# Column sums of the attention values: running row totals kept on GpSimd and finished by four fp32 matmuls per layer

A Trainium2 kernel in raw Bass, reviewed for correctness before it was run.

## The reference

~~~python
import numpy as np
import jax
import jax.numpy as jnp
def _softmax(x, axis=-1):
    return jax.nn.softmax(x, axis=axis)
def _gelu(x):
    return jax.nn.gelu(x, approximate=True)
def _silu(x):
    return jax.nn.silu(x)
def _sigmoid(x):
    return jax.nn.sigmoid(x)
def _layernorm(x, axis=-1, eps=1e-05):
    m = jnp.mean(x, axis=axis, keepdims=True)
    v = jnp.var(x, axis=axis, keepdims=True)
    return (x - m) / jnp.sqrt(v + eps)
def _scatter_add(tgt, idx, src, axis=0):
    return tgt.at[idx].add(src)
def _segment_sum(src, seg, n):
    return jax.ops.segment_sum(src, seg, n)
kernel_name = 'mk_adj_preln_d2_adj_r2_a67b18'
def setup_inputs(seed: int=0):
    np.random.seed(seed)
    _w = jnp.asarray
    def _rec_inputs():
        import jax
        import jax.numpy as jnp
        _gk = jax.random.key(seed)
        x = -4.645e-05 + 0.05002 * jax.random.normal(jax.random.fold_in(_gk, 1), (4096, 128), jnp.float32)
        _w = (1.0 + jnp.arange(4096, dtype=jnp.float32)) ** (-0.5)
        _w = _w / _w.mean()
        _pij = jnp.clip(0.00390625 * _w[:, None] * _w[None, :], 0.0, 1.0)
        _a = jax.random.uniform(jax.random.fold_in(_gk, 2), (4096, 4096)) < _pij
        _af = _a.astype(jnp.float32)
        _af = _af / jnp.maximum(_af.sum(-1, keepdims=True), 1.0)
        adj = _af
        return (x, adj)
    x, adj = _rec_inputs()
    def _L0_gnn_setup():
        import jax, jax.numpy as jnp
        import numpy as np
        EPS = 1e-07
        MAX_TANH = 1.0 - 1e-06
        def _norm(v):
            return jnp.maximum(jnp.linalg.norm(v, axis=-1, keepdims=True), EPS)
        def log_map_zero(y):
            n = _norm(y)
            return jnp.arctanh(jnp.clip(n, 0.0, MAX_TANH)) * y / n
        def exp_map_zero(v):
            n = _norm(v)
            return jnp.tanh(n) * v / n
        def h_add(x, y):
            xy = jnp.sum(x * y, axis=-1, keepdims=True)
            x2 = jnp.sum(x * x, axis=-1, keepdims=True)
            y2 = jnp.sum(y * y, axis=-1, keepdims=True)
            num = (1.0 + 2.0 * xy + y2) * x + (1.0 - x2) * y
            den = 1.0 + 2.0 * xy + x2 * y2
            return num / jnp.maximum(den, EPS)
        def h_mul(x, W):
            return exp_map_zero(log_map_zero(x) @ W)
        key = jax.random.key(seed)
        k1, k2, k3, k4 = jax.random.split(key, 4)
        N, F_IN, F_OUT = (4096, 128, 128)
        x = 0.05 * jax.random.normal(k1, (N, F_IN), dtype=jnp.float32)
        a = (jax.random.uniform(k2, (N, N)) < 0.01).astype(jnp.float32)
        adj = a / jnp.maximum(a.sum(axis=1, keepdims=True), 1.0)
        lim_e = np.sqrt(6.0 / (F_IN + F_IN)) * np.sqrt(2.0)
        lim_l = np.sqrt(6.0 / (2 * F_IN + F_OUT)) * np.sqrt(2.0)
        embed = jax.random.uniform(k3, (F_IN, F_IN), minval=-lim_e, maxval=lim_e, dtype=jnp.float32)
        layer = jax.random.uniform(k4, (2 * F_IN, F_OUT), minval=-lim_l, maxval=lim_l, dtype=jnp.float32)
        embed_bias = jnp.zeros((F_IN,), dtype=jnp.float32)
        layer_bias = jnp.zeros((F_OUT,), dtype=jnp.float32)
        return {'x': x, 'adj': adj, 'embed': embed, 'layer': layer, 'embed_bias': embed_bias, 'layer_bias': layer_bias}
    _L0_gnn_all = _L0_gnn_setup()
    _L0_gnn_in = {k: v for k, v in _L0_gnn_all.items() if k in ('embed', 'layer', 'embed_bias', 'layer_bias')}
    del _L0_gnn_all
    def _L1_gnn_setup():
        import jax, jax.numpy as jnp
        import numpy as np
        N = 4096
        F = 128
        AVG_DEGREE = 32
        NEG_INF = -1000000000.0
        LEAKY_ALPHA = 0.3
        EPS = 1e-12
        def _agnn(x, a, beta):
            x_norm = x / jnp.clip(jnp.linalg.norm(x, axis=-1, keepdims=True), EPS, None)
            scores = beta[0] * (x_norm @ x_norm.T)
            scores = jnp.where(a > 0, scores, NEG_INF)
            attn = jax.nn.softmax(scores, axis=-1)
            return attn @ x
        def _leaky(h):
            return jnp.where(h > 0, h, LEAKY_ALPHA * h)
        key = jax.random.key(seed)
        k1, k2 = jax.random.split(key)
        x = jax.random.normal(k1, (N, F), dtype=jnp.float32)
        a = (jax.random.uniform(k2, (N, N)) < AVG_DEGREE / N).astype(jnp.float32)
        a = jnp.maximum(a, jnp.eye(N, dtype=jnp.float32))
        beta1 = jnp.ones((1,), dtype=jnp.float32)
        beta2 = jnp.ones((1,), dtype=jnp.float32)
        return {'x': x, 'a': a, 'beta1': beta1, 'beta2': beta2}
    _L1_gnn_all = _L1_gnn_setup()
    _L1_gnn_in = {k: v for k, v in _L1_gnn_all.items() if k in ('beta1', 'beta2')}
    del _L1_gnn_all
    return {'x': x, 'adj': adj, 'L0_gnn_embed': _L0_gnn_in['embed'], 'L0_gnn_layer': _L0_gnn_in['layer'], 'L0_gnn_embed_bias': _L0_gnn_in['embed_bias'], 'L0_gnn_layer_bias': _L0_gnn_in['layer_bias'], 'L1_gnn_beta1': _L1_gnn_in['beta1'], 'L1_gnn_beta2': _L1_gnn_in['beta2']}
def reference(x, adj, L0_gnn_embed, L0_gnn_layer, L0_gnn_embed_bias, L0_gnn_layer_bias, L1_gnn_beta1, L1_gnn_beta2):
    import jax
    import jax.numpy as jnp
    def _L0_gnn_ref(x, adj, embed, layer, embed_bias, layer_bias):
        import jax, jax.numpy as jnp
        import numpy as np
        EPS = 1e-07
        MAX_TANH = 1.0 - 1e-06
        def _norm(v):
            return jnp.maximum(jnp.linalg.norm(v, axis=-1, keepdims=True), EPS)
        def log_map_zero(y):
            n = _norm(y)
            return jnp.arctanh(jnp.clip(n, 0.0, MAX_TANH)) * y / n
        def exp_map_zero(v):
            n = _norm(v)
            return jnp.tanh(n) * v / n
        def h_add(x, y):
            xy = jnp.sum(x * y, axis=-1, keepdims=True)
            x2 = jnp.sum(x * x, axis=-1, keepdims=True)
            y2 = jnp.sum(y * y, axis=-1, keepdims=True)
            num = (1.0 + 2.0 * xy + y2) * x + (1.0 - x2) * y
            den = 1.0 + 2.0 * xy + x2 * y2
            return num / jnp.maximum(den, EPS)
        def h_mul(x, W):
            return exp_map_zero(log_map_zero(x) @ W)
        h = h_mul(x, embed)
        h = h_add(h, embed_bias[None, :])
        neigh = exp_map_zero(adj @ log_map_zero(h))
        out = h_mul(jnp.concatenate((x, neigh), axis=1), layer)
        out = h_add(out, layer_bias[None, :])
        return out
    def _L1_gnn_ref(x, a, beta1, beta2):
        import jax, jax.numpy as jnp
        import numpy as np
        N = 4096
        F = 128
        AVG_DEGREE = 32
        NEG_INF = -1000000000.0
        LEAKY_ALPHA = 0.3
        EPS = 1e-12
        def _agnn(x, a, beta):
            x_norm = x / jnp.clip(jnp.linalg.norm(x, axis=-1, keepdims=True), EPS, None)
            scores = beta[0] * (x_norm @ x_norm.T)
            scores = jnp.where(a > 0, scores, NEG_INF)
            attn = jax.nn.softmax(scores, axis=-1)
            return attn @ x
        def _leaky(h):
            return jnp.where(h > 0, h, LEAKY_ALPHA * h)
        h = _leaky(_agnn(x, a, beta1))
        h = _leaky(_agnn(h, a, beta2))
        return h
    h = jnp.maximum(_layernorm(x, axis=-1), 0.0)
    x = x + _L0_gnn_ref(h, adj, L0_gnn_embed, L0_gnn_layer, L0_gnn_embed_bias, L0_gnn_layer_bias)
    h = jnp.maximum(_layernorm(x, axis=-1), 0.0)
    x = x + _L1_gnn_ref(h, adj, L1_gnn_beta1, L1_gnn_beta2)
    return x
_drawn_inputs = setup_inputs
def setup_inputs(seed=0):
    import zlib
    import numpy as np
    out = dict(_drawn_inputs(seed))
    spreads = {'L0_gnn_embed_bias': (0.0, 0.1), 'L0_gnn_layer_bias': (0.0, 0.1)}
    factors = {}
    for name, (base, spread) in spreads.items():
        noise = np.random.default_rng([zlib.crc32(name.encode()), seed]).standard_normal(out[name].shape)
        drawn = base * np.exp(spread * noise) if base else spread * noise
        out[name] = jnp.asarray(drawn.astype(out[name].dtype))
    for name, factor in factors.items():
        out[name] = (out[name] * factor).astype(out[name].dtype)
    return out
~~~

## The kernel before

This version passed the check below.

Parts that the change does not touch are left out, as marked.

~~~python
import numpy as np
import concourse.bass as bass
import concourse.mybir as mybir
from collections import namedtuple
from contextlib import ExitStack
def build(nc, x, adj, adj_t, embed, layer, embed_bias, layer_bias, beta1, beta2, out):
    f32, f16, b16, i32 = mybir.dt.float32, mybir.dt.float16, mybir.dt.bfloat16, mybir.dt.int32
    ACT, ALU, AX = mybir.ActivationFunctionType, mybir.AluOpType, mybir.AxisListType
    ts, ds = bass.ts, bass.ds
    N, F = out.shape
    P = 128
    NB = N // P
    CH = 512
    CB = CH // P
    NC = N // CH
    TB = 4
    NT = NB // TB
    SB = 2
    NS = NB // SB
    ER = 2
    LAG = 4
    AW = 2 * F + 1
    XP = 4
    EPS, MAX_TANH, LN_EPS, NORM_EPS, LEAK = 1e-7, 1.0 - 1e-6, 1e-5, 1e-12, 0.3
    TINY = 1e-30
    FS = 256.0
    P_LOG = 15 * float(np.log(2.0))
    BETA_MAX = 4.0
    SERIES = 0.25
    PW = F + 1
    HB = 2
    HW = HB * CH
    AR = 6
    WR = 3
    MR = 2
    VR = 4
    TINY_SUM = 2.0 ** -105
    QP = 32
    ctx = ExitStack()
    with ctx:
        def sb(name, shape, dt=f32):
            return ctx.enter_context(nc.sbuf_tensor(name, shape, dt))
        def sem(name):
            return ctx.enter_context(nc.semaphore(name))
# ... lines 45 to 68 left out
        WORD_LO, WORD_HI = 0, 1
# ... lines 70 to 83 left out
        w1 = sb("w1", [F, 2 * F])
        w2 = sb("w2", [F, F])
        sums_parts = w1[:, 0:F].bitcast(b16)[:, 0:PW]
        eb = sb("eb", [P, F])
        lb = sb("lb", [P, F])
        bsq = sb("bsq", [P, F])
        y2 = sb("y2", [P, 2])
        beta = sb("beta", [P, 2])
        beta_abs = sb("beta_abs", [P, 2])
        beta_top = sb("beta_top", [P, 1])
        beta_big = sb("beta_big", [P, 1], i32)
        beta_scale = sb("beta_scale", [P, 2])
        beta_bias = sb("beta_bias", [P, 2])
        beta_sign = sb("beta_sign", [P, 2])
        beta_nsign = sb("beta_nsign", [P, 2])
        p_log = sb("p_log", [P, 1])
        sums_all = col_sums[:, 0, 0:PW]
        sums_left = col_sums[:, 1, 0:PW]
        tiny = sb("tiny", [P, P], b16)
        fin = sb("fin", [P, 2, 4, CB])
        ident = sb("ident", [P, P])
        ones = sb("ones", [P, P])
        ht_sb = src0_all[:, 0:2 * N].bitcast(f32)
        web = sb("web", [F, 1])
        ones_h = sb("ones_h", [P, P], f16)
        small = sb("small", [P, 16, NB])
        hh = sb("hh", [P, NB])
        zero = sb("zero", [P, CB])
# ... lines 112 to 117 left out
        s_ps = ctx.enter_context(nc.psum_tensor("s_ps", [P, 2, SB * CH], f32))
        acc_ps = ctx.enter_context(nc.psum_tensor("acc_ps", [P, CB, 512], f32))
# ... lines 120 to 189 left out
        hi_made = sem("hi_made")
        lo_made = sem("lo_made")
        own_made = sem("own_made")
        own_added = sem("own_added")
        mir_turned = sem("mir_turned")
        mir_made = sem("mir_made")
        mir_added = sem("mir_added")
        flushed = sem("flushed")
        row_summed = sem("row_summed")
        sums_copied = sem("sums_copied")
        sums_split = sem("sums_split")
        total_made = sem("total_made")
        inverse_made = sem("inverse_made")
        averaged = sem("averaged")
        leaked = sem("leaked")
        squared = sem("squared")
        row_step = sem("row_step")
        scale_made = sem("scale_made")
        src_hi = sem("src_hi")
# ... lines 209 to 228 left out
        for la in range(2):
            for a in range(NC):
                rows_of.append(Row(la, a, len(half), len(half) + 2 * (NC - a) - 1))
                for b in range(a, NC):
# ... lines 233 to 236 left out
                    for h in range(2):
                        off = off_count[0] if b > a else None
                        off_count[0] += b > a
                        half.append(Half(la, a, b, h, len(half), off, off // 2 if b > a else None, la * NC + a,
                                         own_tile, own_tile + 1))
        NH = len(half)
        LAYER = NH // 2
        NP = NC * (NC - 1) // 2
        row_ending = {r.last: i for i, r in enumerate(rows_of)}
        LAST_CHUNK_AT = 12
        turned_at = {LAST_CHUNK_AT: (0, NC - 1), **{rows_of[a].last + (11 if a == 5 else 10): (1, a) for a in range(NC)}}
        columns_before = {n: sum(m < n for m in turned_at) for n in turned_at}
        SUMS_AT = 2 * NC - 1
        SUMS_AT_OF = {4: (0, 1), 5: (2,), 6: (3,), 7: (4,), 8: (5,), 14: (6,), SUMS_AT: (7,)}
        def tile_wait(eng, q):
            eng.wait_ge(tile_in[q % AR], 16 * (NC + q // AR + 1))
        def at(n):
            return half[n] if 0 <= n < NH else None
        def blocks(r):
            return range(r * CB, (r + 1) * CB)
        def c_last(c):
            return isinstance(c, int) and c == NC - 1
        PAUSES = 12
        ASKS_CHUNK = 5
        ASKS_ROWS = (3, 1)
        block = ctx.enter_context(nc.Block())
        @block.sync
        def _(sp):
# ... lines 265 to 300 left out
            with sp.If(sp.value_load(beta_big[0:1, 0:1]) == 0):
                pair_tiles()
            with sp.Else():
                all_tiles()
        @block.gpsimd
        def _(pool):
            pool.memset(ident[:, :], 0.0).then_inc(consts_made, 1)
            pool.memset(ones[:, :], 1.0).then_inc(consts_made, 1)
            pool.memset(ones_h[:, :], 1.0).then_inc(consts_made, 1)
            pool.memset(p_log[:, :], P_LOG).then_inc(consts_made, 1)
            pool.memset(tiny[:, :], TINY_SUM).then_inc(consts_made, 1)
            pool.wait_ge(consts_made, 5)
            pool.affine_select(out=ident[:, :], in_=ident[:, :], compare_op=ALU.not_equal, fill=1.0,
                               base=0, pattern=[[-1, P]], channel_multiplier=1).then_inc(consts_made, 1)
            pool.wait_ge(consts_made, 6)
            pool.memset(tiny[ds(QP, QP), :], 0.0).then_inc(consts_made, 1)
            pool.wait_ge(consts_made, 7)
            pool.wait_ge(h1_done, NC)
            pool.memset(src[0][:, :, 2 * F:AW], FS).then_inc(consts_made, 1)
            pool.wait_ge(xn_ready[0], NC)
            pool.wait_ge(agg_tiles, NC * NT)
            pool.memset(src[1][:, :, 2 * F:AW], FS).then_inc(consts_made, 1)
            pool.wait_ge(flags, 1)
            with pool.If(pool.value_load(beta_big[0:1, 0:1]) != 0):
                for la in range(2):
                    if la == 0:
                        pool.wait_ge(xt_lo[0], NC)
                    else:
                        pool.wait_ge(pl_done[0], NC * NS)
                        pool.wait_ge(ph_done[0], NC * NS)
                    pool.dma_start(adj_rows, adj_v[0, :, :]).then_inc(rows_in[la], 16)
                    with pool.Fori(1, NB) as b:
                        pool.wait_ge(rows_used[la], b)
                        pool.dma_start(adj_rows, adj_v[ds(b, 1), :, :].rearrange("o p j -> p (o j)"))\
                            .then_inc(rows_in[la], 16)
            with pool.Fori(0, NC) as c:
                pool.wait_ge(out_ready, c + 1)
                pool.dma_start(out_v[:, ds(c * CB, CB), :], x_sb[:, ds(c * CB, CB), :]).then_inc(stored, 16)
            pool.wait_ge(stored, 16 * NC)
        @block.tensor
        def _(pe):
            pe.wait_ge(consts_made, 6)
            pe.wait_ge(embed_in, 16 * 2)
            def h_transposes(r):
# ... lines 345 to 383 left out
            def aggregate(c, parity, prev, prev2):
                agg = acc_ps[:, parity, :]
                for k in range(NT):
# ... lines 387 to 389 left out
                    for b in range(TB):
                        jb = k * TB + b
                        if not prev:
                            pe.wait_ge(v_ready, jb + 1)
                        last = nc.tensor.matmul(agg, v_sb[:, jb, :], ring[:, k, b, :],
                                                start=jb == 0, stop=jb == NB - 1)
# ... lines 396 to 400 left out
                    if prev2 and k == 3:
                        pe.wait_ge(xn_ready[0], c - 1)
                        transposes(0, xt_ps)
            aggregate(0, 0, False, False)
# ... lines 405 to 408 left out
            def column_sums(la, blocks, ps):
                for jb in blocks:
                    last = nc.tensor.matmul(ps, ones_h[:, :], src[la][:, jb, :],
                                            start=jb == blocks[0], stop=jb == blocks[-1])
                last.then_inc(sums_done[la], 1)
            EARLY, LATE = range(NB - CB), range(NB - CB, NB)
            def last_products():
                pe.wait_ge(at_ready, NC)
                layer_product(w_last_ps)
            def before_last_columns():
                pe.wait_ge(xn_ready[0], NC - 1)
                transposes(0, xt_before_ps)
            HI, LO = 0, 1
            TAIL = (2, 1)
            PAIRS = ((HI, HI), (HI, LO), (LO, HI))
# ... lines 424 to 450 left out
            def row_maxima(la):
# ... lines 452 to 461 left out
                pe.wait_ge(neg_ready[la], 1)
                nc.tensor.transpose(s_ps[0:NB, 1, 0:P], ext[:, :], ident[:, :]).then_inc(neg_done[la], 1)
                pe.wait_ge(neg_ready[la], 2)
            def chunk(la, c, first):
# ... lines 466 to 477 left out
                elif la == 0:
                    pe.wait_ge(xn_ready[1], c)
                    transposes(1, slot_ps)
                for t in range(TAIL[la]):
# ... lines 482 to 486 left out
            def shifted_attention(la):
                if la == 0:
                    last_products()
                    before_last_columns()
                    column_sums(0, EARLY, early_ps)
                    pe.wait_ge(xn_ready[0], NC)
                    transposes(0, slot_ps)
                    pe.wait_ge(xt_lo[0], NC)
                else:
                    pe.wait_ge(xt_lo[1], NC)
                row_maxima(la)
                chunk(la, 0, True)
                with pe.Fori(1, NC) as c:
                    chunk(la, c, False)
                for t in range(TAIL[la], LAG):
                    weighted_sum(la, NC - 1, NS - LAG + t)
                if la == 0:
                    pe.wait_ge(consts_made, 9)
                    pe.wait_ge(acc_out[0], NC)
                    column_sums(1, EARLY, early_ps)
                    pe.wait_ge(xn_ready[1], NC)
                    transposes(1, slot_ps)
            def turn_block(x, i):
                u, ib = i // CB, i % CB
                ins = nc.tensor.transpose(turn_ps[:, ib, ts(u, P)], words[x.n % WR][:, ds(u * CH + ib * P, P)],
                                          ident[:, :])
                if i == HB * CB - 1:
# ... lines 514 to 534 left out
            def mirrored_sum(x):
                pe.wait_ge(mir_made, x.off + 1)
                wait(pe, flushed, x.pair)
                if x.off == 0:
                    pe.wait_ge(w_read, NC)
                w = halves(turned[x.off % MR])
                for u in range(HB):
                    for ib in range(CB):
                        col, q = ds(ib * HB * P + u * P, P), x.a * CB + ib
                        o = ds(u * PW, PW)
                        nc.tensor.matmul(mir_ps[:, x.h, o], w[:, WORD_HI, col], src[x.la][:, q, F:AW],
                                         start=ib == 0, stop=False)
                        nc.tensor.matmul(mir_ps[:, x.h, ds(u * PW, F)], w[:, WORD_HI, col], src[x.la][:, q, 0:F],
                                         start=False, stop=False)
                        last = nc.tensor.matmul(mir_ps[:, x.h, o], w[:, WORD_LO, col], src[x.la][:, q, F:AW],
                                                start=False, stop=ib == CB - 1)
                last.then_inc(mir_added, 1)
            def own_sum(x):
                r = rows_of[x.row]
                pe.wait_ge(own_made, x.n + 1)
                if x.n == LAYER:
                    pe.wait_ge(consts_made, 9)
                if x.n == r.first:
                    wait(pe, total_made, x.row)
                if x.n % LAYER == SUMS_AT - 2:
                    pe.wait_ge(sums_copied, x.la + 1)
                w = halves(values[x.n % VR])
                for u in range(HB):
                    for ib in range(CB):
                        col, q = ds(u * CH + ib * P, P), x.b * CB + x.h * HB + u
                        opens = x.n == r.first and u == 0 and ib % 2 == 0
                        nc.tensor.matmul(own_ps[:, ib // 2, ds(ib % 2 * PW, PW)], w[:, WORD_HI, col],
                                         src[x.la][:, q, F:AW], start=opens, stop=False, skip_group_check=True)
                        nc.tensor.matmul(own_ps[:, ib // 2, ds(ib % 2 * PW, F)], w[:, WORD_HI, col],
                                         src[x.la][:, q, 0:F], start=False, stop=False, skip_group_check=True)
                        last = nc.tensor.matmul(own_ps[:, ib // 2, ds(ib % 2 * PW, PW)], w[:, WORD_LO, col],
                                                src[x.la][:, q, F:AW], start=False, stop=False,
                                                skip_group_check=True)
                last.then_inc(own_added, 1)
                if x.n == r.last:
                    pe.wait_ge(sums_split, 4 * x.la + 4)
                    for ib in range(CB):
                        last = nc.tensor.matmul(own_ps[:, ib // 2, ds(ib % 2 * PW, PW)], tiny[:, :], sums_parts,
                                                start=False, stop=True, skip_group_check=True)
                    last.then_inc(row_summed, 1)
            def rows_summed(la, c):
                for jb in range(c * CB, (c + 1) * CB):
                    nc.tensor.matmul(sums_all_ps, ones_h[:, :], src[la][:, jb, F:AW],
                                     start=False, stop=False, skip_group_check=True)
                    last = nc.tensor.matmul(sums_all_ps[:, 0:F], ones_h[:, :], src[la][:, jb, 0:F],
                                            start=False, stop=jb == NB - 1, skip_group_check=True)
                if c == NC - 1:
                    last.then_inc(sums_done[la], 1)
            def columns_turned(n):
                la, c = turned_at[n]
                rows = rows_n[c % 2] if la else t3
                pe.wait_ge(xn_ready[la], c + 1)
                pe.wait_ge(raised, n + 1)
                for b in range(CB):
                    last = nc.tensor.transpose(columns_ps[:, ts(b, P)], rows[:, b, :], ident[:, :])
                last.then_inc(xt_done[la], 1)
            def pairs():
                for n in range(NH + 4):
                    if n == 1:
                        last_products()
                    if at(n):
                        pair_scores(at(n))
                    done, fresh = at(n - 3), at(n - 1)
                    if done and done.off is not None:
                        mirrored_sum(done)
                    if done:
                        own_sum(done)
                    if n % LAYER in SUMS_AT_OF and n < NH:
                        for c in SUMS_AT_OF[n % LAYER]:
                            rows_summed(n // LAYER, c)
                    if n == 1:
                        before_last_columns()
                    if n in turned_at:
                        columns_turned(n)
                    if fresh and fresh.off is not None:
                        turns(fresh)
            pe.wait_ge(flags, 1)
            pe.wait_ge(w_read, NC - 1)
            pe.wait_ge(xt_lo[0], NC - 2)
            pe.wait_ge(consts_made, 8)
            with pe.If(pe.value_load(beta_big[0:1, 0:1]) == 0):
                pairs()
            with pe.Else():
                for la in range(2):
                    pe.wait_ge(consts_made, 8 + la)
                    shifted_attention(la)
        @block.scalar
        def _(act):
            act.dma_start(w1[:, 0:F], embed).then_inc(embed_in, 16)
            act.dma_start(eb[:, :], embed_bias.rearrange("(a f) -> a f", a=1).to_broadcast([P, F]))\
                .then_inc(embed_in, 16)
            for dst, s in ((w1[:, F:2 * F], layer[0:F, :]), (w2[:, :], layer[F:2 * F, :]),
                           (lb[:, :], layer_bias.rearrange("(a f) -> a f", a=1).to_broadcast([P, F])),
                           (beta[:, 0:1], beta1.rearrange("(a f) -> a f", a=1).to_broadcast([P, 1])),
                           (beta[:, 1:2], beta2.rearrange("(a f) -> a f", a=1).to_broadcast([P, 1]))):
# ... lines 635 to 645 left out
            def g_out(r):
                act.wait_ge(g_done, r + 1)
                for b in range(CB):
                    q = r * CB + b
                    nc.scalar.activation(h1_sb[:, q, :], g_ps[r % 2][:, b, :], ACT.Square,
                                         accum_out=small[:, 10, q:q + 1])
                nc.scalar.activation(scr_a[:, ts(r, CB), :], g_ps[r % 2], ACT.Copy).then_inc(g_copied, 1)
            def h1_out(r):
                act.wait_ge(h1_done, r + 1)
                if r == 0:
                    act.wait_ge(g_copied, NC)
                nc.scalar.activation(h1_sb[:, ts(r, CB), :], h1_ps[r % 4], ACT.Copy).then_inc(h1_copied, 1)
            for r in range(NC):
                act.wait_ge(ht_done, r + 1)
# ... lines 660 to 671 left out
            def split_columns(la, c, ps):
                act.wait_ge(xt_done[la], c + 1)
                nc.scalar.activation(xt[la][:, 0, ds(c * CH, CH)], ps, ACT.Copy).then_inc(xt_hi[la], 1)
            def gnn_chunk(c, parity, first):
                act.wait_ge(agg_tiles, c * NT + NT)
# ... lines 677 to 680 left out
                nc.scalar.activation(at_sq, acc_ps[:, parity, :], ACT.Square)
                nc.scalar.activation(at_sb, acc_ps[:, parity, :], ACT.Copy).then_inc(at_ready, 1)
                on(ACT.Tanh, sm(5, CB), sm(4, CB))
                if c_last(c):
# ... lines 685 to 710 left out
            def chunk_rows(c):
# ... lines 712 to 716 left out
                for b in range(CB):
                    last = nc.scalar.activation(t3[:, b, :], t2[:, b, :], ACT.Copy, scale=small[:, 9, b:b + 1])
                last.then_inc(xn_ready[0], 1)
                nc.scalar.activation(src[0][:, ds(c * CB, CB), F:2 * F], t2[:, :, :], ACT.Copy, scale=FS)\
                    .then_inc(told, 1)
# ... lines 722 to 725 left out
            def last_chunk(pause):
# ... lines 727 to 730 left out
                nc.scalar.activation(at_sq, acc_ps[:, 1, :], ACT.Square)
                nc.scalar.activation(at_sb, acc_ps[:, 1, :], ACT.Copy).then_inc(at_ready, 1)
                pause(-1)
                pause(0)
# ... lines 735 to 766 left out
            def sums_leave(la, c):
                act.wait_ge(pv_done[la], c * NS + NS)
                nc.scalar.activation(sums_in, acc_ps[:, :, 0:PW], ACT.Copy).then_inc(acc_out[la], 1)
            def ask_of(la, c, n):
                act.wait_ge(asked, c * ASKS_ROWS[la] + (asks_la[la] + n + 1))
# ... lines 772 to 785 left out
            def normalised(c):
                ask_of(0, c, 2)
                for b in range(CB):
                    last = nc.scalar.activation(t3[:, b, :], t1[:, b, :], ACT.Copy, scale=small[:, 1, b:b + 1])
                last.then_inc(xn_ready[1], 1)
            def column_sums_leave(la, part, ps):
                act.wait_ge(sums_done[la], part + 1)
                nc.scalar.activation(col_sums[:, part, :], ps, ACT.Copy).then_inc(sums_out[la], 1)
            def chunk(la, c, first):
                for t in range(NS):
# ... lines 796 to 831 left out
            def raise_scores(x):
                act.wait_ge(scored, x.n + 1)
                wait(act, own_added, x.n + 1 - VR)
                nc.scalar.activation(values[x.n % VR], score_ps, ACT.Exp, bias=beta_bias[:, x.la:x.la + 1],
                                     scale=beta_scale[:, x.la:x.la + 1]).then_inc(raised, 1)
            def high_halves(x):
                act.wait_ge(raised, x.n + 1)
                wait(act, own_made, x.n + 1 - WR)
                old = at(x.n - WR)
                if old and old.off is not None:
                    act.wait_ge(mir_turned, old.off + 1)
                nc.scalar.activation(halves(words[x.n % WR])[:, WORD_HI, :], values[x.n % VR], ACT.Copy)\
                    .then_inc(hi_made, 1)
            def first_flush(x):
# ... lines 846 to 848 left out
                nc.scalar.activation(mirror_sums[:, ds(x.b * CB, CB), :].rearrange("p (k b) w -> p k (b w)", k=2),
                                     mir_ps, ACT.Copy).then_inc(flushed, 1)
            def first_total(i):
                act.wait_ge(row_summed, i + 1)
                wait(act, inverse_made, i)
                nc.scalar.activation(sums_in.rearrange("p (k b) w -> p k (b w)", k=2), own_ps, ACT.Copy)\
                    .then_inc(total_made, 1)
            def row_averages(i):
                act.wait_ge(inverse_made, i + 1)
                for b in range(CB):
                    last = nc.scalar.activation(rows_x[i % 2][:, b, :], sums_in[:, b, 0:F], ACT.Copy,
                                                scale=fin[:, i % 2, 0, b:b + 1])
                last.then_inc(averaged, 1)
            def row_squares(i):
                act.wait_ge(leaked, i + 1)
                wait(act, xt_done[1], i - 1)
                for b in range(CB):
                    last = nc.scalar.activation(rows_n[i % 2][:, b, :], rows_x[i % 2][:, b, :], ACT.Square,
                                                accum_out=fin[:, i % 2, 1, b:b + 1])
                last.then_inc(squared, 1)
                nc.scalar.activation(src[1][:, ds(i * CB, CB), F:2 * F], rows_x[i % 2], ACT.Copy, scale=FS)\
                    .then_inc(src_hi, 1)
            def row_normalised(i):
                act.wait_ge(scale_made, i + 1)
                for b in range(CB):
                    last = nc.scalar.activation(rows_n[i % 2][:, b, :], rows_x[i % 2][:, b, :], ACT.Copy,
                                                scale=fin[:, i % 2, 2, b:b + 1])
                last.then_inc(xn_ready[1], 1)
            def columns_leave(n):
                la, c = turned_at[n]
                act.wait_ge(xt_done[la], c + 1)
                if la:
                    wait(act, xt_lo[1], c)
                nc.scalar.activation(columns[la], columns_ps, ACT.Copy).then_inc(columns_out, 1)
            def columns_high(n):
                la, c = turned_at[n]
                act.wait_ge(columns_out, columns_before[n] + 1)
                nc.scalar.activation(xt[la][:, 0, ds(c * CH, CH)], columns[la], ACT.Copy).then_inc(xt_hi[la], 1)
            def slot(n):
                if n % LAYER == SUMS_AT + 1:
                    la = n // LAYER
                    act.wait_ge(sums_done[la], 1)
                    if la:
                        act.wait_ge(row_summed, NC)
                    nc.scalar.activation(sums_all, sums_all_ps, ACT.Copy).then_inc(sums_copied, 1)
                    act.wait_ge(sums_copied, la + 1)
                    nc.scalar.activation(sums_parts, sums_all, ACT.Copy).then_inc(sums_split, 1)
                if n - 1 in turned_at:
                    columns_leave(n - 1)
                    columns_high(n - 1)
                i, x = row_ending.get(n - 4), at(n - 4)
                first = x and x.off is not None and x.h == 1 and x.a == 0
                if i is not None and rows_of[i].a == 0:
                    first_total(i)
# ... lines 903 to 932 left out
        def _(dve):
            step = Chain(dve, vec)
            answers, asks = [0, 0], [0]
            V = nc.vector
# ... lines 937 to 1045 left out
            step(V.tensor_tensor(x2, x2, sm(2, NB), ALU.mult))
            V.tensor_scalar(scr_b[:, 0, :], eb[:, :], small[:, 13, 0:1], None, ALU.mult).then_inc(bias_part, 1)
            for b in range(NB):
                if b + 1 < NB:
# ... lines 1050 to 1061 left out
            step(V.tensor_tensor(beta_top[:, :], beta_abs[:, 0:1], beta_abs[:, 1:2], ALU.max))
            V.tensor_scalar(beta_big[:, :], beta_top[:, :], BETA_MAX, None, ALU.is_gt).then_inc(flags, 1)
            assert asks[0] == answers[1]
            start = answers[1]
# ... lines 1066 to 1070 left out
            def gnn_chunk(c, first):
                w_in = w_last_ps if c_last(c) else w_ps
                rows = ds(c * CB, CB)
                both, squares = slice(CB, 2 * CB), small[:, 2, 0:2 * CB]
                dve.wait_ge(w_done, c + 1)
                norm(sm(4, CB), sm(1, CB), n_ps, EPS, CB)
                ask(V.tensor_copy(sm(4, CB), sm(4, CB)))
                if c_last(c):
                    split_columns(0, c - 1, xt_before_ps)
                answered()
                step(V.tensor_tensor(sm(3, CB), sm(5, CB), sm(1, CB), ALU.mult))
                for b in range(CB):
                    ins = V.scalar_tensor_tensor(t1[:, b, :], w_in[:, b, :], small[:, 3, b:b + 1],
                                                 h1_sb[:, c * CB + b, :], ALU.mult, ALU.add)
                step(ins)
                V.tensor_tensor(sm(7, CB), sm(3, CB), sm(3, CB), ALU.mult)
                for b in range(CB):
                    ins = V.scalar_tensor_tensor(t2[:, b, :], t1[:, b, :], 1.0, t1[:, b, :], ALU.mult, ALU.mult,
                                                 accum_out=small[:, 2, CB + b:CB + b + 1])
                step(ins)
                V.tensor_tensor(sm(7, CB), sm(7, CB), n_ps, ALU.mult)
                for b in range(CB):
                    ins = V.scalar_tensor_tensor(t2[:, b, :], t1[:, b, :], 1.0, lb[:, :], ALU.mult, ALU.mult,
                                                 accum_out=small[:, 9, b:b + 1])
                step(ins)
                V.tensor_copy(sm(10, CB), small[:, 2, both]).then_inc(w_read, 1)
                dve.wait_ge(w_read, c + 1)
                step(V.tensor_tensor(small[:, 2, 0:CB], sm(7, CB), hh[:, rows], ALU.add))
                norm(sm(0, 2 * CB), sm(1, 2 * CB), squares, EPS, 2 * CB)
                atanh_over(sm(2, CB), sm(0, CB), sm(1, CB), CB)
# ... lines 1101 to 1103 left out
                for b in range(CB):
                    ins = V.tensor_scalar(t2[:, b, :], lb[:, :], small[:, 13, b:b + 1], None, ALU.mult)
                step(ins)
                for b in range(CB):
# ... lines 1108 to 1139 left out
                for b in range(CB):
                    ins = V.tensor_scalar(t3[:, b, :], t2[:, b, :], small[:, 1, b:b + 1], FS, ALU.mult, ALU.mult)
                ins.then_inc(xn_ready[0], 1)
            both, squares = slice(CB, 2 * CB), small[:, 2, 0:2 * CB]
            def chunk_product(w_in, c):
                answered()
                step(V.tensor_tensor(sm(3, CB), sm(5, CB), sm(1, CB), ALU.mult))
                for b in range(CB):
                    ins = V.scalar_tensor_tensor(t1[:, b, :], w_in[:, b, :], small[:, 3, b:b + 1],
                                                 h1_sb[:, c * CB + b, :], ALU.mult, ALU.add)
                ask(ins)
                V.tensor_tensor(sm(7, CB), sm(3, CB), sm(3, CB), ALU.mult)
            def chunk_bias(c):
                for b in range(CB):
                    ins = V.scalar_tensor_tensor(t2[:, b, :], t1[:, b, :], 1.0, lb[:, :], ALU.mult, ALU.mult,
                                                 accum_out=small[:, 9, b:b + 1])
                step(ins)
                V.tensor_tensor(sm(7, CB), sm(7, CB), n_ps, ALU.mult).then_inc(w_read, 1)
                dve.wait_ge(w_read, c + 1)
                V.tensor_tensor(small[:, 2, 0:CB], sm(7, CB), hh[:, ds(c * CB, CB)], ALU.add)
            def chunk_norms(c):
                answered()
                step(V.tensor_copy(sm(10, CB), small[:, 2, both]))
                norm(sm(0, 2 * CB), sm(1, 2 * CB), squares, EPS, 2 * CB)
            def chunk_sum():
                for b in range(CB):
                    ins = V.tensor_scalar(t2[:, b, :], lb[:, :], small[:, 13, b:b + 1], None, ALU.mult)
                step(ins)
                for b in range(CB):
                    ins = V.scalar_tensor_tensor(t1[:, b, :], t1[:, b, :], small[:, 12, b:b + 1], t2[:, b, :],
                                                 ALU.mult, ALU.add)
                step(ins)
# ... lines 1172 to 1197 left out
            STEPS = 82
# ... lines 1199 to 1273 left out
            def leaky(la, c):
# ... lines 1275 to 1278 left out
                else:
                    step(ins)
                    rows = ds(c * CB, CB)
                    V.tensor_tensor(x_sb[:, rows, :], x_sb[:, rows, :], t1[:, :, :], ALU.add).then_inc(out_ready, 1)
            def rows_lo(c):
                rows = ds(c * CB, CB)
# ... lines 1285 to 1287 left out
            NORM_PARTS = 13
            def norm_part(la_c, i):
# ... lines 1290 to 1301 left out
                elif i == NORM_PARTS - 1:
                    V.tensor_scalar(y, y, 1.0 / NORM_EPS, FS, ALU.min, ALU.mult).then_inc(asked, 1)
                    return
                elif i % 3 == 0:
# ... lines 1306 to 1312 left out
            ROWS = (2 + NORM_PARTS - 1, 3)
            TOLD_ROWS = (3, 1)
# ... lines 1315 to 1359 left out
            def row_maxima(la):
                dve.wait_ge(xt_lo[la], NC)
                with dve.Fori(0, NB) as b:
                    dve.wait_ge(rows_in[la], b * 16 + 16)
                    for j in range(NC):
# ... lines 1365 to 1367 left out
                        dve.wait_ge(sm_done[la], b * NC + (j + 1))
                        V.scalar_tensor_tensor(t2[:, :, :].rearrange("p b f -> p (b f)"), s_ps[:, 0, 0:CH],
                                               beta_sign[:, la:la + 1], t1[:, :, :].rearrange("p b f -> p (b f)"),
                                               ALU.mult, ALU.add).then_inc(max_step[la], 1)
                        dve.wait_ge(max_step[la], b * (2 * NC) + (2 * j + 2))
                        V.tensor_reduce(ext8[:, j:j + 1], t2[:, :, :].rearrange("p b f -> p (b f)"),
                                        axis=AX.X, op=ALU.max).then_inc(sm_read[la], 1)
                    dve.wait_ge(sm_read[la], b * NC + NC)
                    V.tensor_reduce(ext[:, ds(b, 1)], ext8[:, :], axis=AX.X, op=ALU.max).then_inc(rows_used[la], 1)
                dve.wait_ge(rows_used[la], NB)
                V.tensor_scalar(ext[:, :], ext[:, :], -2.0 * FS ** 2, beta_nsign[:, la:la + 1],
                                ALU.max, ALU.mult).then_inc(neg_ready[la], 1)
                dve.wait_ge(neg_done[la], 1)
                V.tensor_copy(neg_t[:, :], s_ps[0:NB, 1, 0:P]).then_inc(neg_ready[la], 1)
                dve.wait_ge(neg_ready[la], 2)
            def shifted_attention(la):
                if la == 0:
                    gnn_turn(NC - 1, False)
                    split_columns(0, NC - 1, slot_ps)
                row_maxima(la)
                shift_rows(la, 0)
                chunk(la, 0, True)
                with dve.Fori(1, NC) as c:
                    chunk(la, c, False)
                p_lo(la, NC - 1, NS - 1)
                averages(la, NC - 1)
                mean_rows(la, NC - 1, 0)
                mean_rows(la, NC - 1, 1)
# ... lines 1396 to 1413 left out
            def mirrored_mask(x):
                dve.wait_ge(mir_turned, x.off + 1)
                wait(dve, mir_added, x.off + 1 - MR)
                if x.h == 0:
                    tile_wait(dve, x.mir_tile)
# ... lines 1419 to 1436 left out
            def row_leaky(i):
                t, r = rows_x[i % 2], rows_of[i]
                dve.wait_ge(averaged, i + 1)
                V.scalar_tensor_tensor(t, t, LEAK, t, ALU.mult, ALU.max).then_inc(leaked, 1)
                if r.la == 1:
                    dve.wait_ge(leaked, i + 1)
                    q = ds(r.a * CB, CB)
                    V.tensor_tensor(x_sb[:, q, :], x_sb[:, q, :], t, ALU.add).then_inc(out_ready, 1)
            def row_scale(i, part):
# ... lines 1446 to 1461 left out
                else:
                    newton()
                    newton()
                    V.tensor_scalar(y, y, 1.0 / NORM_EPS, FS, ALU.min, ALU.mult).then_inc(scale_made, 1)
            row_steps = [0]
            def low_rows(i):
# ... lines 1468 to 1527 left out
def kernel(x, adj, L0_gnn_embed, L0_gnn_layer, L0_gnn_embed_bias, L0_gnn_layer_bias, L1_gnn_beta1, L1_gnn_beta2):
# ... lines 1529 to 1538 left out
    args = [nc.dram_tensor(k, a.shape, mybir.dt.float32, kind="ExternalInput").ap() for k, a in arrays.items()]
    out = nc.dram_tensor("out_0", x.shape, mybir.dt.float32, kind="ExternalOutput").ap()
# ... lines 1541 to 1543 left out
~~~

## The change

The paired attention path needs the sum over all nodes of each layer's value rows. TensorE used to form it from the split fp16 source with 64 matmuls per layer, spread over many steps. GpSimd, otherwise idle, now adds each finished chunk of rows into a running fp32 total (`summed_rows`). TensorE reduces that total over partitions with four fp32 matmuls per layer at one step, and ScalarE applies the factor `FS` on the way out. The count column is a constant, so it is set once with a memset.

~~~diff
--- before.py
+++ after.py
@@ -98,8 +98,10 @@
         beta_nsign = sb("beta_nsign", [P, 2])
         p_log = sb("p_log", [P, 1])
         sums_all = col_sums[:, 0, 0:PW]
         sums_left = col_sums[:, 1, 0:PW]
+        summed_rows = [h_all[:, (1 + MR) * HW:(1 + MR) * HW + CB * F].rearrange("p (b f) -> p b f", f=F),
+                       (eb, lb, bsq, w2)]
         tiny = sb("tiny", [P, P], b16)
         fin = sb("fin", [P, 2, 4, CB])
         ident = sb("ident", [P, P])
         ones = sb("ones", [P, P])
@@ -195,8 +197,9 @@
         mir_made = sem("mir_made")
         mir_added = sem("mir_added")
         flushed = sem("flushed")
         row_summed = sem("row_summed")
+        rows_added = sem("rows_added")
         sums_copied = sem("sums_copied")
         sums_split = sem("sums_split")
         total_made = sem("total_made")
         inverse_made = sem("inverse_made")
@@ -246,9 +249,8 @@
         LAST_CHUNK_AT = 12
         turned_at = {LAST_CHUNK_AT: (0, NC - 1), **{rows_of[a].last + (11 if a == 5 else 10): (1, a) for a in range(NC)}}
         columns_before = {n: sum(m < n for m in turned_at) for n in turned_at}
         SUMS_AT = 2 * NC - 1
-        SUMS_AT_OF = {4: (0, 1), 5: (2,), 6: (3,), 7: (4,), 8: (5,), 14: (6,), SUMS_AT: (7,)}
         def tile_wait(eng, q):
             eng.wait_ge(tile_in[q % AR], 16 * (NC + q // AR + 1))
         def at(n):
             return half[n] if 0 <= n < NH else None
@@ -316,13 +318,29 @@
             pool.memset(tiny[ds(QP, QP), :], 0.0).then_inc(consts_made, 1)
             pool.wait_ge(consts_made, 7)
             pool.wait_ge(h1_done, NC)
             pool.memset(src[0][:, :, 2 * F:AW], FS).then_inc(consts_made, 1)
-            pool.wait_ge(xn_ready[0], NC)
+            pool.memset(sums_all[:, F:PW], N * FS).then_inc(consts_made, 1)
+            pool.memset(summed_rows[0], 0.0).then_inc(rows_added, 1)
+            for c in range(NC):
+                pool.wait_ge(xn_ready[0], c + 1)
+                pool.wait_ge(rows_added, c + 1)
+                pool.tensor_tensor(summed_rows[0], summed_rows[0], t2[:, :, :], ALU.add).then_inc(rows_added, 1)
             pool.wait_ge(agg_tiles, NC * NT)
             pool.memset(src[1][:, :, 2 * F:AW], FS).then_inc(consts_made, 1)
             pool.wait_ge(flags, 1)
-            with pool.If(pool.value_load(beta_big[0:1, 0:1]) != 0):
+            with pool.If(pool.value_load(beta_big[0:1, 0:1]) == 0):
+                for i in range(NC):
+                    pool.wait_ge(leaked, i + 1)
+                    pool.wait_ge(rows_added, NC + i + 1)
+                    for b in range(CB):
+                        if i == 0:
+                            ins = pool.tensor_copy(summed_rows[1][b][:, :], rows_x[0][:, b, :])
+                        else:
+                            ins = pool.tensor_tensor(summed_rows[1][b][:, :], summed_rows[1][b][:, :],
+                                                     rows_x[i % 2][:, b, :], ALU.add)
+                    ins.then_inc(rows_added, 1)
+            with pool.Else():
                 for la in range(2):
                     if la == 0:
                         pool.wait_ge(xt_lo[0], NC)
                     else:
@@ -500,9 +518,9 @@
                     chunk(la, c, False)
                 for t in range(TAIL[la], LAG):
                     weighted_sum(la, NC - 1, NS - LAG + t)
                 if la == 0:
-                    pe.wait_ge(consts_made, 9)
+                    pe.wait_ge(consts_made, 10)
                     pe.wait_ge(acc_out[0], NC)
                     column_sums(1, EARLY, early_ps)
                     pe.wait_ge(xn_ready[1], NC)
                     transposes(1, slot_ps)
@@ -552,9 +570,9 @@
             def own_sum(x):
                 r = rows_of[x.row]
                 pe.wait_ge(own_made, x.n + 1)
                 if x.n == LAYER:
-                    pe.wait_ge(consts_made, 9)
+                    pe.wait_ge(consts_made, 10)
                 if x.n == r.first:
                     wait(pe, total_made, x.row)
                 if x.n % LAYER == SUMS_AT - 2:
                     pe.wait_ge(sums_copied, x.la + 1)
@@ -576,16 +594,15 @@
                     for ib in range(CB):
                         last = nc.tensor.matmul(own_ps[:, ib // 2, ds(ib % 2 * PW, PW)], tiny[:, :], sums_parts,
                                                 start=False, stop=True, skip_group_check=True)
                     last.then_inc(row_summed, 1)
-            def rows_summed(la, c):
-                for jb in range(c * CB, (c + 1) * CB):
-                    nc.tensor.matmul(sums_all_ps, ones_h[:, :], src[la][:, jb, F:AW],
-                                     start=False, stop=False, skip_group_check=True)
-                    last = nc.tensor.matmul(sums_all_ps[:, 0:F], ones_h[:, :], src[la][:, jb, 0:F],
-                                            start=False, stop=jb == NB - 1, skip_group_check=True)
-                if c == NC - 1:
-                    last.then_inc(sums_done[la], 1)
+            def rows_summed(la):
+                pe.wait_ge(rows_added, (1 + la) * NC + 1)
+                for b in range(CB):
+                    rows = summed_rows[0][:, b, :] if la == 0 else summed_rows[1][b][:, :]
+                    last = nc.tensor.matmul(sums_all_ps[:, 0:F], ones[:, :], rows,
+                                            start=False, stop=b == CB - 1, skip_group_check=True)
+                last.then_inc(sums_done[la], 1)
             def columns_turned(n):
                 la, c = turned_at[n]
                 rows = rows_n[c % 2] if la else t3
                 pe.wait_ge(xn_ready[la], c + 1)
@@ -603,11 +620,10 @@
                     if done and done.off is not None:
                         mirrored_sum(done)
                     if done:
                         own_sum(done)
-                    if n % LAYER in SUMS_AT_OF and n < NH:
-                        for c in SUMS_AT_OF[n % LAYER]:
-                            rows_summed(n // LAYER, c)
+                    if n % LAYER == SUMS_AT - 1:
+                        rows_summed(n // LAYER)
                     if n == 1:
                         before_last_columns()
                     if n in turned_at:
                         columns_turned(n)
@@ -620,9 +636,9 @@
             with pe.If(pe.value_load(beta_big[0:1, 0:1]) == 0):
                 pairs()
             with pe.Else():
                 for la in range(2):
-                    pe.wait_ge(consts_made, 8 + la)
+                    pe.wait_ge(consts_made, 8 + 2 * la)
                     shifted_attention(la)
         @block.scalar
         def _(act):
             act.dma_start(w1[:, 0:F], embed).then_inc(embed_in, 16)
@@ -854,8 +870,10 @@
                 nc.scalar.activation(sums_in.rearrange("p (k b) w -> p k (b w)", k=2), own_ps, ACT.Copy)\
                     .then_inc(total_made, 1)
             def row_averages(i):
                 act.wait_ge(inverse_made, i + 1)
+                if 2 <= i < NC + 2:
+                    act.wait_ge(rows_added, NC + i)
                 for b in range(CB):
                     last = nc.scalar.activation(rows_x[i % 2][:, b, :], sums_in[:, b, 0:F], ACT.Copy,
                                                 scale=fin[:, i % 2, 0, b:b + 1])
                 last.then_inc(averaged, 1)
@@ -889,9 +907,10 @@
                     la = n // LAYER
                     act.wait_ge(sums_done[la], 1)
                     if la:
                         act.wait_ge(row_summed, NC)
-                    nc.scalar.activation(sums_all, sums_all_ps, ACT.Copy).then_inc(sums_copied, 1)
+                    nc.scalar.activation(sums_all[:, 0:F], sums_all_ps[:, 0:F], ACT.Copy, scale=FS)\
+                        .then_inc(sums_copied, 1)
                     act.wait_ge(sums_copied, la + 1)
                     nc.scalar.activation(sums_parts, sums_all, ACT.Copy).then_inc(sums_split, 1)
                 if n - 1 in turned_at:
                     columns_leave(n - 1)
@@ -1083,8 +1102,9 @@
                     ins = V.scalar_tensor_tensor(t1[:, b, :], w_in[:, b, :], small[:, 3, b:b + 1],
                                                  h1_sb[:, c * CB + b, :], ALU.mult, ALU.add)
                 step(ins)
                 V.tensor_tensor(sm(7, CB), sm(3, CB), sm(3, CB), ALU.mult)
+                dve.wait_ge(rows_added, c + 1)
                 for b in range(CB):
                     ins = V.scalar_tensor_tensor(t2[:, b, :], t1[:, b, :], 1.0, t1[:, b, :], ALU.mult, ALU.mult,
                                                  accum_out=small[:, 2, CB + b:CB + b + 1])
                 step(ins)
@@ -1149,8 +1169,9 @@
                                                  h1_sb[:, c * CB + b, :], ALU.mult, ALU.add)
                 ask(ins)
                 V.tensor_tensor(sm(7, CB), sm(3, CB), sm(3, CB), ALU.mult)
             def chunk_bias(c):
+                dve.wait_ge(rows_added, c + 1)
                 for b in range(CB):
                     ins = V.scalar_tensor_tensor(t2[:, b, :], t1[:, b, :], 1.0, lb[:, :], ALU.mult, ALU.mult,
                                                  accum_out=small[:, 9, b:b + 1])
                 step(ins)
@@ -1382,8 +1403,9 @@
                 dve.wait_ge(neg_ready[la], 2)
             def shifted_attention(la):
                 if la == 0:
                     gnn_turn(NC - 1, False)
+                    dve.wait_ge(rows_added, NC + 1)
                     split_columns(0, NC - 1, slot_ps)
                 row_maxima(la)
                 shift_rows(la, 0)
                 chunk(la, 0, True)
~~~

## The check

The check is the build for the chip, then a run in the instruction-level simulator with its race detector on. The run must end, and the outputs must be finite and agree with the reference within bounds. The ways it can end:

A. it passes
B. a data race: two accesses to the same memory (SBUF, PSUM or DRAM) that nothing orders, a PSUM bank conflict among them
C. a semaphore race: a wait that different increments can meet, or an increment or clear that is not ordered with a wait and can change what the wait sees
D. deadlock or hang: instructions wait on each other for ever, whether the build finds the cycle, the simulator stops, or the run times out
E. NaN or inf turns up in an output or on the way
F. wrong values: finite, but they differ from the reference by more than the check allows
G. a read of memory that was never written or still holds another tile's data, or an access out of bounds
H. the build refuses the kernel: no space, an operand or instruction that the hardware rules do not allow, or a check of the builder such as low-precision accumulation
I. the chip stops the program with an error

## The review, before the run

Sizes: NC = 8, CB = 4, 72 halves per layer, `SUMS_AT` = 15. With beta = 1 the flag is 0, so the paired branch runs.

**`consts_made`.** There is one new increment: `src[0]` gives 8, the `sums_all` memset 9, `src[1]` 10. The PE waits became 10 and `8 + 2 * la`, which match. Increments 8 and 9 follow each other on Pool with no wait between. That is safe if one engine's increments count as ordered, which `own_added` on PE already relies on.

**`rows_added`.** The memset gives 1 and the layer-0 adds end at 9. The layer-1 loop ends at 17. `rows_summed` waits for `(1 + la) * NC + 1`, which is 9 and 17. Exact.

**`t2`.** Pool's add c−1 raises the count to c+1. DVE waits `rows_added, c + 1` before the first visible write of `t2` in both `gnn_chunk` and `chunk_bias`. Safe, with no cycle.

**`rows_x`.** Pool's trip i−2 gives NC+i, and `row_averages(i)` waits for exactly that for i = 2..9. Safe.

**`eb, lb, bsq, w2` as totals.** Pool writes them after `leaked` ≥ 1. That follows `averaged`, `inverse_made`, `total_made` and `row_summed`, so PE's `last_products` and DVE's uses of `lb` are past.

**`summed_rows[0]` inside `h_all`.** It is zeroed after `h1_done` reaches NC. The aliases of `h_all` are left out, so this stays a smaller doubt.

**Numerics.** The total is FS·Σh as before, and N·FS = 2^20 is exact. The accumulation is fp32.

**Written bits.** `sums_all_ps` is accumulated with `start=False` only. It must share a bank with `own_ps`, whose row opening at step 3 clears the bits. A `mir_ps` bank would have been cleared repeatedly during the old accumulation. The first new matmul overwrites and the other three add. Column F is no longer written or read.

**Bank sharing with `own_ps`: least trusted.** `own_sum` writes both `own_ps` banks on every call. ScalarE's copy out of `sums_all_ps` therefore has to be kept apart from every `own_sum`.

- Before, the last part of the sums was issued at step 15, after `own_sum(12)`, since `done = at(n - 3)`. The next call was `own_sum(13)`. It is guarded by `if x.n % LAYER == SUMS_AT - 2: pe.wait_ge(sums_copied, x.la + 1)`, and 15 − 2 = 13.
- Now `if n % LAYER == SUMS_AT - 1` issues the sums at step 14, after `own_sum(11)`. The next call is `own_sum(12)` at step 15. It waits for `own_made` but not for `sums_copied`. The guard still sits on 13.

The copy is the first work in ScalarE's `slot(16)` and waits only for `sums_done[la]`, already raised at step 14.

Another edge could still order it after `own_sum(12)`, so the order of ScalarE's work matters. `columns_turned(n)` waits for `raised, n + 1`, so `columns_ps` reuses the score banks. `columns_leave(n - 1)` in `slot(n)` must then come before `raise_scores` of half n. So `slot(16)` lies between the raises of halves 15 and 16.

The raise of half 15 waits for `own_added` ≥ 12, which covers `own_sum(11)` only. Half 16 would cover `own_sum(12)`, but it comes after the copy. The `first_flush` in slot 15 depends on the mirrored sum of half 11. `high_halves` waits for `own_made` and `mir_turned`. None of these reaches `own_sum(12)`.

So TensorE's matmuls of `own_sum(12)` into the bank of `sums_all_ps` and ScalarE's read of the same bank are unordered in both directions. The columns are disjoint, but the Trainium skill's PSUM page says a TensorE write and a ScalarE read of one bank and quadrant collide whatever columns they touch. Layer 1 repeats this with half 84. Moving the guard to `SUMS_AT - 3`, or the sums back to step 15, would close it.

**Build.** Operands are fp32 in SBUF with ordinary slices, and Pool touches no PSUM. Nothing here looks refusable.

Chances: A 15%, B 68%, C 6%, D 2%, E 1%, F 4%, G 2%, H 1%, I 1%.

Forecast: B.

## The result

The version failed with a data race.

~~~text
PsumBankConflict: PSUM bank conflict (core 0): Activation READ(acc_ps) and the earlier PE WRITE(acc_ps) both use PSUM bank 4, partitions 0-31, and nothing orders them: the earlier instruction is PE instruction #1246 and engine Activation is only synchronized with PE instructions through #1204. Two engines may not access one 2048-byte PSUM bank within the same 32-partition quadrant at the same time, reads included and whether or not their bytes overlap (here partitions 0-127 on PE and 0-127 on Activation): the bank is one single-ported RAM per partition and the hardware does not arbitrate. On trn2 the NEFF runs to completion and NRT reports TRAINIUM_NC_ERROR_TYPE_PSUM_COLLISION (NRT_EXEC_COMPLETED_WITH_ERR, code 1004), a colliding read can return corrupted data and a colliding Activation or DVE write is mostly dropped; measured for every pairing of a PE write, an Activation read or write and a DVE read or write in one block, clean across quadrants and across banks. Order the two with a semaphore wait, or put them on different banks. (neuron-cc's scheduler fences such pairs, in a pass concourse does not run; Tile serializes the accesses to each PSUM bank.)
Prior Instruction I-2036 :  PE Matmult out=[dt.float32@acc_ps_set+129:[[2048, 128], [1, 129]]] in=[dt.float16@src0_set+6553:[[8224, 128], [1, 129]], dt.float16@work_set+1280:[[12288, 128], [2, 128]]] start_tensor_calc=False stop_tensor_calc=False tile_size=(128, 128) tile_position=(0, 0) 
Current Instruction I-13038 : ACT Activation wait:S[sums_done0]>=1 out=[dt.float32@col_sums_set:[[514, 128], [1, 128]]] in=[dt.float32@acc_ps_set+258:[[2048, 128], [1, 128]], 0, 256, 0] func=ActivationFunctionType.Copy  update:S[sums_copied]++1
~~~

## The repair

A later version passed the same check. Against the failing version:

~~~diff
--- before.py
+++ after.py
@@ -615,19 +615,19 @@
                     if n == 1:
                         last_products()
                     if at(n):
                         pair_scores(at(n))
                     done, fresh = at(n - 3), at(n - 1)
                     if done and done.off is not None:
                         mirrored_sum(done)
                     if done:
                         own_sum(done)
-                    if n % LAYER == SUMS_AT - 1:
+                    if n % LAYER == SUMS_AT and n < NH:
                         rows_summed(n // LAYER)
                     if n == 1:
                         before_last_columns()
                     if n in turned_at:
                         columns_turned(n)
                     if fresh and fresh.off is not None:
                         turns(fresh)
             pe.wait_ge(flags, 1)
             pe.wait_ge(w_read, NC - 1)
~~~

## Why

**The fault.** `sums_all_ps` shares a PSUM bank with `own_ps`, and the change moved the end of the sums from step 15 to step 14 without moving the wait that protects ScalarE's read of them.

The tool message fixes the layout. ScalarE reads `acc_ps_set+258`, 128 wide, with `wait:S[sums_done0]>=1` and `update:S[sums_copied]++1`. This is the copy `nc.scalar.activation(sums_all[:, 0:F], sums_all_ps[:, 0:F], ACT.Copy, scale=FS)` in layer 0. Offset 258 is 2 × PW, directly after the two 129-wide `own_ps` regions of the same bank.

**Which PE write it meets.**
- The moving operand starts at `src0_set+6553`. Since 6553 = 25 × 257 + 128, it is `src[0][:, 25, F:AW]`, so q = 25 = `x.b * CB + x.h * HB + u`, which gives b = 6, h = 0, u = 1.
- The output at +129 is `ib` = 1.
- The other operand starts at 1280 = 2 × (512 + 128) with step 2, so it is the `WORD_LO` half, at base 0 of `work`.
- In row a = 0, b = 6 and h = 0 is half 12, and 12 % `VR` = 0 fits that base.
- With `ib` 2 and 3 in the next bank, this is the last write of `own_sum(12)` to bank 4, the 18th of its 24 matmuls.

**Why nothing orders the two.**
- In `pairs()`, `done = at(n - 3)`, so step 14 issues `own_sum(11)` and then `rows_summed(0)`, which raises `sums_done`.
- Step 15 issues `pair_scores` of half 15, then `mirrored_sum` and `own_sum` of half 12.
- The guard `if x.n % LAYER == SUMS_AT - 2:` still names half 13, so `own_sum(12)` does not wait for `sums_copied`.
- In layer 0 ScalarE's copy waits only for `sums_done`, already raised at step 14.
- Its latest visible knowledge of PE is `act.wait_ge(scored, x.n + 1)` in `raise_scores`, whose increment is in left-out lines.
- The message's gap, #1204 to #1246, is 42. That equals the 24 matmuls of `mirrored_sum` plus 18 of `own_sum`. If waits carry no numbers of their own, #1204 is the end of `pair_scores` for half 15. This is an inference.

**The repair.** `if n % LAYER == SUMS_AT and n < NH:` moves the call back to step 15, after `own_sum(12)`. Matmuls complete in program order, so `sums_done` now implies that `own_sum(12)` has finished. The next writer, `own_sum(13)` at step 16, already waits for `sums_copied`. Both sides of the read are ordered, so this is a cure and does not merely silence the checker.

The `n < NH` part changes nothing: steps 144 to 147 have remainders 0 to 3, never 15. The new GpSimd totals, the `rows_added` waits, the memsets and the renumbered `consts_made` waits are all kept in the passing version and have nothing to do with the fault.

**What is not settled.** The run stopped at the first conflict. Layer 1 has the same pattern (sums at step 86, `own_sum(84)` at 87), but no run shows it failing. Moving the guard to half 12 instead was not run; the left-out ScalarE lines could make it wait in a circle.

## On a chip

Yes, when the two accesses overlap in time. The Trainium skill's PSUM page says a TensorE write and a ScalarE read of one bank and quadrant at the same time raise `PSUM_COLLISION` even on disjoint columns, and that colliding reads mostly return wrong data. Here that could put wrong column sums into `sums_all`, and from there into `sums_parts`; no chip run of this kernel is shown.

## The review in hindsight

The review was right and named the exact pair: ScalarE's copy in `slot(16)` against `own_sum(12)`. The deciding step was to write down which `own_sum` came before and after the sums in each version. It then checked the unchanged guard against that: "15 − 2 = 13", while the next call had become half 12. It placed `sums_all_ps` in an `own_ps` bank by reasoning about the written bits, and the offset 258 in the message confirms this.

One flaw is real though harmless here. For the raise of half 15 it listed "waits for `own_added` ≥ 12, which covers `own_sum(11)` only", and left out the line above it, `act.wait_ge(scored, x.n + 1)`. That wait is the later edge, since the scores of half 15 are issued in step 15. It does not save the kernel, because `pairs()` calls `pair_scores(at(n))` before `own_sum(done)`. That call order should have been cited to close the case.

The repair it offered second, putting the sums back at step 15, is the one that passed; its first, moving the guard, was not run.

## What to carry to other kernels

When work moves to another step of a software pipeline, find every guard whose index was derived from the old step and recompute it. Here the wait keyed to `SUMS_AT - 2` stayed while the sums moved to `SUMS_AT - 1`.

For a PSUM region that shares a bank with another accumulator, list, for each other engine, the last access to that bank before and the first access after each read of that region, and name the semaphore for each side. Disjoint columns do not make the accesses independent: order is needed per bank and quadrant.
